# A change to a kernel

A Trainium2 kernel in raw Bass for eight cores. Each change is traced through the code before it is run; then its result is given, and at the end why.

## The inputs

From the reference program:

~~~python
kernel_name = 'mk_lm_tower_d1_tok_ids512_r4_b547d7'
~~~

The reference program's inputs, by name, type and shape, before any split over the cores:

~~~text
x: int32 [32, 512]
L0_tok_emb_weight: float32 [125, 128]
L0_tok_conv_weight: float32 [128, 1, 2]
L0_attn_attention_weights: float32 [128, 128]
L0_ffn_Ins_tk: float32 [1, 16, 128]
L0_ffn_gate_w: float32 [128, 8]
L0_ffn_expert_w: float32 [8, 128, 128]
L0_ffn_expert_b: float32 [8, 128]
L0_ffn_gamma_w: float32 [8, 128]
L0_ffn_beta_w: float32 [8, 128, 128]
L0_ffn_rmod_w: float32 [128, 8]
~~~

## The kernel

This version passes the check below. Parts that the changes do not touch are left out, as marked.

~~~python
import concourse.bass as bass
from concourse import mybir
from contextlib import ExitStack
def tower_kernel(
    nc: bass.Bass,
    tokens: bass.AP,
    emb_weight: bass.AP,
    conv_weight: bass.AP,
    attn_weight: bass.AP,
    instructions: bass.AP,
    gate_weight: bass.AP,
    expert_weight: bass.AP,
# ... lines 13 to 17 left out
):
# ... lines 19 to 23 left out
    AX = mybir.AxisListType
    B, S = tokens.shape
    V, D = emb_weight.shape
    E = gate_weight.shape[1]
    NI = instructions.shape[1]
    P = 128
    J = S // P
# ... lines 31 to 45 left out
    with ctx:
# ... lines 47 to 63 left out
        gate_w = sb("gate_w", [P, E], fp32)
        gate_hi = sb("gate_hi", [P, E], fp16)
        gate_lo = sb("gate_lo", [P, E], fp16)
# ... lines 67 to 70 left out
        expert_b = sb("expert_b", [E, D], fp32)
        beta_w = sb("beta_w", [P, E, D], fp32)
# ... lines 73 to 77 left out
        mean_of = sb("mean_of", [P, E * (P + 1)], fp32)
        own_column = sb("own_column", [E, P], fp32)
        gam_of = sb("gam_of", [E, P], fp32)
# ... lines 81 to 84 left out
        bias_row = sb("bias_row", [P, D], fp32)
# ... lines 86 to 96 left out
        weight_top = sb("weight_top", [P, 3], fp32)
        bias_max = sb("bias_max", [P, 1], fp32)
        bias_top = sb("bias_top", [P, 1], fp32)
# ... lines 100 to 103 left out
        inv_step = sb("inv_step", [P, 5], fp32)
# ... lines 105 to 113 left out
        ident = sb("ident", [P, P], fp32)
        centre = sb("centre", [P, P], fp32)
# ... lines 116 to 171 left out
        ps_y = [bank(f"ps_y{n}") for n in range(2)]
        ps_o = [bank(f"ps_o{n}") for n in range(2)]
# ... lines 174 to 176 left out
        ps_embed = [ps_a, ps_o[0], ps_o[1], ps_b]
        ps_tokens = [ps_y[0], ps_y[1], ps_y[0], ps_y[1]]
# ... lines 179 to 185 left out
        loaded = {n: sem(f"loaded_{n}") for n in ("emb", "conv", "attn", "gate", "expert", "bias", "beta", "small")}
# ... lines 187 to 192 left out
        consts_made = sem("consts_made")
        pool_setup = sem("pool_setup")
        dve_setup = sem("dve_setup")
        ident16_made = sem("ident16_made")
        sixteenth_made = sem("sixteenth_made")
        rows_cleared = sem("rows_cleared")
        rows_made = sem("rows_made")
# ... lines 200 to 215 left out
        means_out = sem("means_out")
        mean_cleared = sem("mean_cleared")
        mean_masked = sem("mean_masked")
        gam_ready = sem("gam_ready")
        scales_ready = sem("scales_ready")
        centre_made = sem("centre_made")
        gate_mm = sem("gate_mm")
        expert_mm = sem("expert_mm")
        expert_hi_done = sem("expert_hi_done")
# ... lines 225 to 230 left out
        gate_ready = sem("gate_ready")
        experts_ready = sem("experts_ready")
        gam_y_ready = sem("gam_y_ready")
        bias_scaled = sem("bias_scaled")
# ... lines 235 to 238 left out
        h_relu = sem("h_relu")
# ... lines 240 to 249 left out
        phi_done = sem("phi_done")
# ... lines 251 to 253 left out
        exp_done = sem("exp_done")
# ... lines 255 to 264 left out
        h2lo_done = sem("h2lo_done")
# ... lines 266 to 288 left out
        def y_slot(b, j):
            i = b * J + j
            first = SPARE_FROM * J
            if i < first:
                return ps_y, i - 1
            if i % 2:
                return ps_s, (i - 2 if i - 2 > first else None)
            return ps_y, (i - 2 if i - 2 >= first else first - 1)
        block = ctx.enter_context(nc.Block())
        @block.sync
        def _(sp):
            sp.dma_start(emb[0:112, :], emb_weight[0:112, :]).then_inc(loaded["emb"], 16)
            sp.dma_start(emb[112:V, :], emb_weight[112:V, :]).then_inc(loaded["emb"], 16)
            sp.dma_start(attn_w[:, :], attn_weight).then_inc(loaded["attn"], 16)
            sp.dma_start(gate_w[:, :], gate_weight).then_inc(loaded["gate"], 16)
            sp.dma_start(ins_w[:, :], instructions[0, :, :]).then_inc(loaded["small"], 16)
            sp.dma_start(gamma_w[:, :], gamma_weight).then_inc(loaded["small"], 16)
            sp.dma_start(rmod_w[:, :], rmod_weight).then_inc(loaded["small"], 16)
            sp.dma_start(expert_b[:, :], expert_bias).then_inc(loaded["bias"], 16)
            sp.dma_start(expert_w[:, :, :], expert_weight.rearrange("e l d -> l e d")).then_inc(loaded["expert"], 16)
            sp.dma_start(beta_w[:, :, :], beta_weight.rearrange("e h d -> h e d")).then_inc(loaded["beta"], 16)
            for b in range(B - 1):
                for pair in range(J // 2):
                    sp.wait_ge(finished[b][pair], 2)
                sp.dma_start(out_rows[b, :, :, :], out_sb[b][:, :, :]).then_inc(out_stored, 16)
            for half in range(2):
                js = slice(half * J // 2, (half + 1) * J // 2)
                sp.wait_ge(finished[B - 1][half], 2)
                sp.dma_start(out_rows[B - 1, :, js, :], out_sb[B - 1][:, js, :]).then_inc(out_stored, 16)
            sp.wait_ge(out_stored, 16 * (B + 1))
        @block.tensor
        def _(pe):
            def keep_warm(bank, count):
# ... lines 322 to 331 stand in the diff
                pe.wait_ge(one_made, 1)
                pe.wait_ge(loaded["conv"], 16)
                for k in range(2):
                    last = nc.tensor.transpose(ps_o[0][:, k:k + 1], conv[:, k:2 * D:2], one[:, :])
                last.then_inc(conv_mm, 1)
            def spread_conv_max():
                pe.wait_ge(ident_made, 1)
                pe.wait_ge(conv_max_found, 1)
                nc.tensor.transpose(ps_s[0][:, 0:P], conv_max[:, :].to_broadcast([P, P]), ident[:, :])\
                  .then_inc(conv_max_mm, 1)
            def spread_emb_max():
                pe.wait_ge(emb_max_found, 1)
                nc.tensor.transpose(ps_o[1][:, 0:V], emb_max[0:V, :].to_broadcast([V, P]), ident[0:V, 0:V])\
                  .then_inc(emb_max_mm, 1)
            def spread_taps():
                pe.wait_ge(taps_split, 1)
                for part, columns in enumerate((taps_hi, taps_lo)):
                    for k in range(2):
                        at = (2 * part + k) * D
                        last = nc.tensor.matmul(ps_s[1][0:V, at:at + D], columns[:, k:k + 1].to_broadcast([P, V]),
                                                ident16[:, :], start=True, stop=True)
                last.then_inc(taps_mm, 1)
            def spread_attn_max():
                pe.wait_ge(taps_split, 1)
                pe.wait_ge(attn_max_found, 1)
# ... lines 357 to 366 stand in the diff
                pe.wait_ge(onehot_ready[2], 1)
                pe.wait_ge(onehot_ready[3], 1)
                pe.wait_ge(sixteenth_made, 1)
                pe.wait_ge(loaded["small"], 48)
                nc.tensor.matmul(ps_y[0][:, 0:P], ins_w[:, :], sixteenth[:, :], start=True, stop=True)\
                  .then_inc(means_mm, 1)
                nc.tensor.transpose(ps_y[1][:, 0:E], gamma_w[:, :], ident[0:E, 0:E]).then_inc(means_mm, 1)
            def mean_products():
                pe.wait_ge(means_out, 2)
                nc.tensor.matmul(ps_y[1][:, 0:E], ins_mean[:, :], rmod_w[:, :], start=True, stop=True)
                nc.tensor.matmul(ps_y[1][:, E:2 * E], ins_mean[:, :], gamma_t[:, :], start=True, stop=True)
                nc.tensor.matmul(ps_y[1][0:E, P:2 * P], gamma_t[:, :], ins_mean[:, :], start=True, stop=True)\
# ... lines 379 to 394 stand in the diff
            def bias_products():
# ... lines 396 to 410 stand in the diff
                if b == 0:
                    pe.wait_ge(table_ready, 1)
                for part in range(2):
                    if b == 0 and part == 1:
                        pe.wait_ge(table_ready, 2)
                    for j in range(J):
                        for tap in range(2):
                            toks = onehot[b][0:V, tap + j:tap + j + J * (P - 1) + 1:J]
                            last = nc.tensor.matmul(ps_embed[b][:, j * D:(j + 1) * D], toks,
                                                    (table_hi, table_lo)[part][0:V, tap, :],
                                                    start=(part == 0 and j == 0 and tap == 0),
                                                    stop=(part == 1 and j == J - 1 and tap == 1))
                last.then_inc(h_mm, 1)
            def turn_u1(b):
                if b == 0:
                    pe.wait_ge(h_relu, 2)
                else:
                    pe.wait_ge(plo_done, b)
                for j in range(J):
                    pe.wait_ge(u1_done[b], j + 1)
                    last = nc.tensor.transpose(ps_a[:, j * P:(j + 1) * P], u1[b][:, j, 0:D], ident[:, :])
                last.then_inc(t_mm, 1)
            def project(b):
                if b == 0:
                    pe.wait_ge(attn_ready, 1)
                pe.wait_ge(utlo_done, b + 1)
                for n, (w, u) in enumerate(((attn_hi, uT_hi), (attn_hi, uT_lo), (attn_lo, uT_hi))):
                    last = nc.tensor.matmul(ps_a[:, :], w[:, :], u[b][:, :], start=(n == 0), stop=(n == 2))
                last.then_inc(p_mm, 1)
            def scores(b, t):
# ... lines 441 to 458 stand in the diff
                for t in range(J):
                    last = nc.tensor.matmul(o, probs[b % 2][:, t, s * P:(s + 1) * P], u1[b][:, t, 0:D + 1],
                                            start=(t == 0), stop=(t == J - 1))
                last.then_inc(o_mm, 1)
            def turn_h2(b, half):
                if half == 0:
                    if b == 0:
                        pe.wait_ge(h_relu, 2 * B)
                    elif b < B - 1:
                        pe.wait_ge(acc_init, b)
                    else:
                        pe.wait_ge(plo_done, B)
                pe.wait_ge(h2_done, b * 2 + half + 1)
                for j in range(half * J // 2, (half + 1) * J // 2):
                    last = nc.tensor.transpose(ps_ffn[b][:, j * P:(j + 1) * P], h2[b][:, j, :], ident[:, :])
                last.then_inc(h2_mm, 1)
            def gate(b):
                if b == 0:
                    pe.wait_ge(gate_ready, 1)
                pe.wait_ge(h2lo_done, b + 1)
                for j in range(J):
                    rows = slice(j * P, (j + 1) * P)
                    for n, (h, w) in enumerate(((h2T_hi, gate_hi), (h2T_hi, gate_lo), (h2T_lo, gate_hi))):
                        last = nc.tensor.matmul(ps_ffn[b][:, j * E:(j + 1) * E], h[b][:, rows], w[:, :],
# ... lines 483 to 489 stand in the diff
            def bias_rows(b):
                if b == 0:
                    pe.wait_ge(bias_ready, 1)
                pe.wait_ge(ct_done, b + 1)
                nc.tensor.matmul(ps_ffn[b][:, :], cT[b][:, :], bias_blocks[:, :, :], start=True, stop=True)\
                  .then_inc(b_mm, 1)
            def experts(b, j, half):
# ... lines 497 to 503 stand in the diff
                elif before >= 0:
                    if half:
                        pe.wait_ge(y_odd_done, before + 1)
                    else:
                        pe.wait_ge(acc_step[before % 2], (before // 2 + 1) * HE)
                rows = slice(j * P, (j + 1) * P)
                es = slice(half * HE, (half + 1) * HE)
                for n, (h, w) in enumerate(((h2T_hi, expert_hi), (h2T_hi, expert_lo), (h2T_lo, expert_hi))):
                    last = nc.tensor.matmul(banks[half][:, :], h[b][:, rows], w[:, es, :],
                                            start=(n == 0), stop=(n == 2))
                last.then_inc(y_odd_mm if half else y_even_mm, 1)
            pe.wait_ge(warm_made, 1)
# ... lines 516 to 518 left out
            spread_conv_max()
            keep_warm(ps_b, 1)
            spread_rows(0)
            spread_emb_max()
            spread_rows(1)
            keep_warm(ps_b, 1)
            spread_taps()
            keep_warm(ps_b, 4)
            embed(0)
            spread_attn_max()
            spread_rows(2)
            embed(1)
            spread_rows(3)
# ... lines 532 to 563 stand in the diff
            experts(0, 0, 0)
            turn_u1(3)
            scores(2, 0)
            experts(0, 0, 1)
            attend(1, 0)
            attend(1, 1)
            attend(1, 2)
            turn_combine(0)
            attend(1, 3)
            bias_rows(0)
            scores(2, 1)
            project(3)
            turn_h2(1, 0)
# ... lines 577 to 635 left out
        def _(act):
            act.dma_start(conv[:, :], conv_weight.rearrange("d o k -> o (d k)")).then_inc(loaded["conv"], 16)
# ... lines 638 to 640 left out
            def one_hot_on_scalar(b):
                act.wait_ge(tokens_made, 1)
                act.wait_ge(rows_mm, b + 1)
                nc.scalar.activation(off[b][0:V, :], ps_y[b % 2][0:V, :], ACT.Abs, bias=minus_id[0:V, 0:1])\
# ... lines 645 to 648 left out
            def attn_out():
                act.wait_ge(loaded["attn"], 16)
                act.wait_ge(attn_scaled, 1)
                nc.scalar.activation(attn_hi[:, :], attn_w[:, :], ACT.Copy, scale=inv_step[:, 0:1])\
                  .then_inc(attn_hi_done, 1)
            def means_copy():
                act.wait_ge(means_mm, 1)
                nc.scalar.activation(ins_mean[:, :], ps_y[0][:, 0:P], ACT.Copy).then_inc(means_out, 1)
                act.wait_ge(means_mm, 2)
                nc.scalar.activation(gamma_t[:, :], ps_y[1][:, 0:E], ACT.Copy).then_inc(means_out, 1)
            def experts_hi(half):
                act.wait_ge(scales_ready, 1)
                act.wait_ge(expert_mm, half + 1)
                es = slice(half * HE, (half + 1) * HE)
                centred = ps_y[half][:, :].rearrange("p (e d) -> p e d", e=HE)
                nc.scalar.activation(expert_hi[:, es, :], centred, ACT.Copy, scale=inv_step[:, 2:3])
                nc.scalar.activation(expert_lifted[:, es, :], centred, ACT.Copy, scale=inv_step[:, 2:3])\
                  .then_inc(expert_hi_done, 1)
            def relu(b):
# ... lines 668 to 671 left out
                for half in range(halves):
                    js = slice(half * J // halves, (half + 1) * J // halves)
                    nc.scalar.activation(h1[b][:, js, :],
                                         ps_embed[b][:, :].rearrange("p (j d) -> p j d", j=J)[:, js, :], ACT.Relu,
                                         scale=h_scale[:, 0:1]).then_inc(h_relu, 2 // halves)
# ... lines 677 to 684 left out
            def p_hi(b):
                act.wait_ge(p_mm, b + 1)
                nc.scalar.activation(pT_hi[b][:, :], ps_a[:, :], ACT.Copy, scale=PROJ_SCALE).then_inc(phi_done, 1)
            def tanh(b, t):
                i = b * J + t
                act.wait_ge(s_mm, i + 1)
                if i >= 4:
                    act.wait_ge(exp_done, i // 2 - 1)
                nc.scalar.activation(th[t // 2][:, t % 2, :], ps_s[t % 2][:, :], ACT.Tanh, scale=unscale[:, 0:1])\
                  .then_inc(tanh_done, 1)
            def exp(b, pair):
# ... lines 696 to 698 left out
                nc.scalar.activation(probs[b % 2][:, 2 * pair:2 * pair + 2, :], th[pair][:, :, :], ACT.Exp)\
                  .then_inc(exp_done, 1)
# ... lines 701 to 710 left out
            def y_out(b, j):
                i = b * J + j
                if j == 0:
                    act.wait_ge(pick_step, b * PICK + PICK_Y)
                act.wait_ge(y_odd_mm, i + 1)
                if i >= 8:
                    act.wait_ge(halves_done, i - 7)
                for n in range(HE):
                    y = y_slot(b, j)[0][1][:, n * D:(n + 1) * D]
                    last = nc.scalar.activation(y_odd[i // 2 % 4][:, i % 2, n, :], y, ACT.Copy,
                                                scale=combine_y[b][:, j, HE + n:HE + n + 1])
                last.then_inc(y_odd_done, 1)
            one_hot_on_scalar(0)
            one_hot_on_scalar(1)
            relu(0)
# ... lines 726 to 731 stand in the diff
            tanh(0, 0)
            tanh(0, 1)
            norm_1(1)
# ... lines 735 to 741 stand in the diff
            norm_1(2)
            experts_hi(0)
            u1_hi(2)
            norm_1(3)
            tanh(1, 0)
            experts_hi(1)
            tanh(1, 1)
            h2_hi(0)
            p_hi(2)
            exp(1, 0)
            tanh(1, 2)
            tanh(1, 3)
            gate_exp(0)
# ... lines 755 to 796 left out
        def _(dve):
            count = [0]
            def link(ins):
                count[0] += 1
                ins.then_inc(dve_setup, 1)
                dve.wait_ge(dve_setup, count[0])
            def powers(cols):
                link(nc.vector.tensor_scalar(step_of[:, cols].bitcast(i32), step_of[:, cols].bitcast(i32),
                                             EXPONENT_BITS, None, ALU.bitwise_and))
                link(nc.vector.reciprocal(inv_step[:, cols], step_of[:, cols]))
            def measure_emb():
                dve.wait_ge(loaded["emb"], 32)
                nc.vector.tensor_reduce(emb_max[0:V, :], emb[0:V, :], AX.X, ALU.max, apply_absolute_value=True)\
                  .then_inc(emb_max_found, 1)
            def measure_conv():
                dve.wait_ge(conv_mm, 1)
                nc.vector.tensor_reduce(conv_max[:, :], ps_o[0][:, 0:2], AX.X, ALU.max, apply_absolute_value=True)\
                  .then_inc(conv_max_found, 1)
            def quant_conv():
                dve.wait_ge(conv_max_mm, 1)
                link(nc.vector.tensor_reduce(quant_top[:, 1:2], ps_s[0][:, 0:P], AX.X, ALU.max))
                link(nc.vector.tensor_scalar(quant_step[:, 1:2], quant_top[:, 1:2], 1.0 / QMAX, None, ALU.mult))
                link(nc.vector.reciprocal(quant_inv[:, 1:2], quant_step[:, 1:2]))
            def quant_emb():
                dve.wait_ge(emb_max_mm, 1)
                link(nc.vector.tensor_reduce(quant_top[:, 0:1], ps_o[1][:, 0:V], AX.X, ALU.max))
                link(nc.vector.tensor_scalar(quant_step[:, 0:1], quant_top[:, 0:1], 1.0 / QMAX, None, ALU.mult))
                link(nc.vector.reciprocal(quant_inv[:, 0:1], quant_step[:, 0:1]))
            def split_taps():
                nc.vector.tensor_scalar(taps_coarse[:, :], ps_o[0][:, 0:2], quant_inv[:, 1:2], COARSE * ROUND,
                                        ALU.mult, ALU.add)
                link(nc.vector.tensor_scalar(taps_round[:, :], ps_o[0][:, 0:2], quant_inv[:, 1:2], ROUND,
                                             ALU.mult, ALU.add))
                link(nc.vector.tensor_scalar(taps_hi[:, :], taps_coarse[:, :], COARSE * ROUND, None, ALU.subtract))
                nc.vector.scalar_tensor_tensor(taps_lo[:, :], taps_round[:, :], ROUND, taps_hi[:, :],
                                               ALU.subtract, ALU.subtract).then_inc(taps_split, 1)
            def quantize_emb():
                link(nc.vector.tensor_scalar(emb_q[0:V, :], emb[0:V, :], quant_inv[0:V, 0:1], ROUND,
# ... lines 835 to 838 left out
            def make_table():
                dve.wait_ge(taps_mm, 1)
                rows = emb_q[0:V, :].unsqueeze(1).to_broadcast([V, 2, D])
# ... lines 842 to 845 left out
            def measure_attn():
                dve.wait_ge(loaded["attn"], 16)
                nc.vector.tensor_reduce(weight_max[:, 0:1], attn_w[:, :], AX.X, ALU.max, apply_absolute_value=True)\
                  .then_inc(attn_max_found, 1)
            def measure_gate():
                dve.wait_ge(loaded["gate"], 16)
                nc.vector.tensor_reduce(weight_max[:, 1:2], gate_w[:, :], AX.X, ALU.max, apply_absolute_value=True)\
                  .then_inc(weight_max_found, 1)
            def measure_experts():
                dve.wait_ge(loaded["expert"], 16)
                nc.vector.tensor_reduce(weight_max[:, 2:3], expert_w[:, :, :], AX.XY, ALU.max,
                                        apply_absolute_value=True).then_inc(weight_max_found, 1)
            def scale_attn():
                dve.wait_ge(attn_max_mm, 1)
                link(nc.vector.tensor_reduce(weight_top[:, 0:1], ps_s[0][:, 0:P], AX.X, ALU.max))
                link(nc.vector.tensor_scalar(step_of[:, 0:1], weight_top[:, 0:1], 1.0 / LIFT, TINY,
                                             ALU.mult, ALU.max))
                powers(slice(0, 1))
                nc.vector.tensor_scalar(unscale[:, 0:1], step_of[:, 0:1], 1.0 / (LIFT * LIFT * PROJ_SCALE),
                                        None, ALU.mult).then_inc(attn_scaled, 1)
            def make_scales():
                dve.wait_ge(h_scaled, 1)
# ... lines 868 to 874 stand in the diff
                powers(slice(1, 4))
                nc.vector.tensor_scalar(unscale[:, 1:3], step_of[:, 1:3], step_of[:, 3:4], LIFT / H_LIFT,
                                        ALU.mult, ALU.mult)
                nc.vector.tensor_scalar(unscale[:, 3:4], inv_step[:, 3:4], H_LIFT / LIFT, None, ALU.mult)\
                  .then_inc(scales_ready, 1)
            def split_attn():
                dve.wait_ge(attn_hi_done, 1)
                nc.vector.scalar_tensor_tensor(attn_lo[:, :], attn_w[:, :], inv_step[:, 0:1], attn_hi[:, :],
                                               ALU.mult, ALU.subtract).then_inc(attn_ready, 1)
# ... lines 884 to 891 stand in the diff
                dve.wait_ge(consts_made, 1)
                nc.vector.tensor_copy(router_gamma[:, :], ps_y[1][:, 0:E])
                link(nc.vector.tensor_copy(gam[:, :], ps_y[1][:, E:2 * E]))
                nc.vector.tensor_tensor(gam_of[:, :], ps_y[1][0:E, P:2 * P], own_column[:, :], ALU.mult)\
                  .then_inc(gam_ready, 1)
            def scale_gam():
                dve.wait_ge(scales_ready, 1)
                dve.wait_ge(gam_ready, 1)
                nc.vector.tensor_scalar(gam_y[:, :], gam[:, :], unscale[:, 2:3], None, ALU.mult)\
# ... lines 901 to 914 stand in the diff
                  .then_inc(bias_scaled, 1)
            def one_hot(b):
                dve.wait_ge(tokens_made, 1)
                dve.wait_ge(rows_mm, b + 1)
                nc.vector.tensor_scalar(onehot[b][0:V, 1:S + 1], ps_y[b % 2][0:V, :], vocab_id[0:V, 0:1], None,
                                        ALU.is_equal).then_inc(onehot_ready[b], 1)
            def stats_1(b):
                for j in range(J):
                    if b == 0 and j % (J // 2) == 0:
                        dve.wait_ge(h_relu, 1 + 2 * j // J)
                    elif j == 0:
                        dve.wait_ge(h_relu, 2 * b + 2)
                    last = nc.vector.bn_stats(stats1[b][:, j, :], h1[b][:, j, :])
                last.then_inc(st1_done, 1)
            def aggregate_1(b):
                dve.wait_ge(st1_done, b + 1)
                nc.vector.memset(idle[:, b:b + 1], 0.0)
                for j in range(J):
                    last = nc.vector.bn_aggr(mv1[b][:, j, :], stats1[b][:, j, :])
                last.then_inc(mv1_done, 1)
# ... lines 935 to 937 left out
            def shift_1(b):
                dve.wait_ge(rstd1_done, b + 1)
                nc.vector.scalar_tensor_tensor(shift1[b][:, :], mv1[b][:, :, 0], -1.0, rstd1[b][:, :],
                                               ALU.mult, ALU.mult).then_inc(shift1_done[b], 1)
# ... lines 942 to 950 left out
            def p_lo(b):
                dve.wait_ge(phi_done, b + 1)
                nc.vector.scalar_tensor_tensor(pT_lo[b][:, :], ps_a[:, :], PROJ_SCALE, pT_hi[b][:, :],
                                               ALU.mult, ALU.subtract).then_inc(plo_done, 1)
            def invert_sums(b, half):
                dve.wait_ge(o_mm, b * J + half * 2 + 2)
                nc.vector.reciprocal(inv_z[b][:, half, :], ps_o[half][:, D::O_STEP]).then_inc(invz_done, 1)
            def residual(b, half):
                dve.wait_ge(invz_done, b * 2 + half + 1)
                for n in range(2):
                    last = nc.vector.scalar_tensor_tensor(
                        h2[b][:, 2 * half + n, :], ps_o[half][:, n * O_STEP:n * O_STEP + D], inv_z[b][:, half, n:n + 1],
                        h1[b][:, 2 * half + n, :], ALU.mult, ALU.add)
                last.then_inc(h2_done, 1)
            def stats_2(b):
                dve.wait_ge(h2_done, b * 2 + 2)
                for j in range(J):
                    last = nc.vector.bn_stats(stats2[b][:, j, :], h2[b][:, j, :])
                last.then_inc(st2_done, 1)
            def aggregate_2(b):
                dve.wait_ge(st2_done, b + 1)
                nc.vector.memset(idle[:, B + b:B + b + 1], 0.0)
                for j in range(J):
                    last = nc.vector.bn_aggr(mv2[b][:, j, :], stats2[b][:, j, :])
                last.then_inc(mv2_done, 1)
            def h2_lo(b):
                dve.wait_ge(h2hi_done, b + 1)
                nc.vector.scalar_tensor_tensor(h2T_lo[b][:, :], ps_ffn[b][:, :], unscale[:, 3:4], h2T_hi[b][:, :],
                                               ALU.mult, ALU.subtract).then_inc(h2lo_done, 1)
            def routing(b, n):
                def over(x):
                    return x.unsqueeze(2).to_broadcast([P, J, E])
                def every_tile(x):
                    return x.unsqueeze(1).to_broadcast([P, J, E])
                if n > 1 and n != 5:
                    dve.wait_ge(route, b * ROUTE + n - 1)
                if n == 1:
                    dve.wait_ge(g_mm, b + 1)
                    dve.wait_ge(gate_scaled, b + 1)
                    ins = nc.vector.tensor_tensor(routed("gated", b),
                                                  ps_ffn[b][:, 0:J * E].rearrange("p (j e) -> p j e", j=J),
                                                  over(gate_scale[b][:, :]), ALU.mult)
                elif n == 2:
                    ins = nc.vector.tensor_tensor(routed("logits", b), routed("gated", b), every_tile(router_gamma[:, :]),
                                                  ALU.add)
                elif n == 3:
                    ins = nc.vector.tensor_reduce(top1[b][:, :], routed("logits", b), AX.X, ALU.max)
                elif n == 4:
                    ins = nc.vector.tensor_tensor(below[b][:, :, :], routed("logits", b), over(top1[b][:, :]),
                                                  ALU.subtract)
                elif n == 5:
                    ins = nc.vector.tensor_tensor(routed("below", b), routed("logits", b), over(top1[b][:, :]),
                                                  ALU.subtract)
                elif n == 6:
                    ins = nc.vector.scalar_tensor_tensor(routed("rank1", b), routed("below", b), 0.0,
                                                         first_wins[:, :, :], ALU.is_equal, ALU.mult)
                elif n == 7:
                    ins = nc.vector.tensor_reduce(best1[b][:, :], routed("rank1", b), AX.X, ALU.max)
                elif n == 8:
                    ins = nc.vector.tensor_tensor(pick1[b][:, :, :], routed("rank1", b), over(best1[b][:, :]),
                                                  ALU.is_equal)
                elif n == 9:
                    ins = nc.vector.scalar_tensor_tensor(routed("rest", b), pick1[b][:, :, :], MASKED,
                                                         routed("below", b), ALU.mult, ALU.add)
                elif n == 10:
                    ins = nc.vector.tensor_reduce(top2[b][:, :], routed("rest", b), AX.X, ALU.max)
                elif n == 11:
                    ins = nc.vector.tensor_tensor(routed("tied2", b), routed("rest", b), over(top2[b][:, :]),
                                                  ALU.is_equal)
                elif n == 12:
                    ins = nc.vector.tensor_tensor(routed("rank2", b), routed("tied2", b), first_wins[:, :, :], ALU.mult)
                elif n == 13:
                    ins = nc.vector.tensor_reduce(best2[b][:, :], routed("rank2", b), AX.X, ALU.max)
                else:
                    ins = nc.vector.tensor_tensor(routed("pick2", b), routed("rank2", b), over(best2[b][:, :]),
                                                  ALU.is_equal)
                ins.then_inc(route, 1)
            def softmax_sum(b):
                dve.wait_ge(gexp_done, b + 1)
                nc.vector.tensor_reduce(expo_sum[b][:, :], expo[b][:, :, :], AX.X, ALU.add).then_inc(zsum_done, 1)
# ... lines 1031 to 1033 left out
            def combine_weights(b, n):
                if n > 1:
                    dve.wait_ge(pick_step, b * PICK + n - 1)
                if n == 1:
                    dve.wait_ge(route, (b + 1) * ROUTE)
                    ins = nc.vector.tensor_tensor(routed("picks", b), pick1[b][:, :, :], routed("pick2", b), ALU.add)
                elif n == 2:
                    dve.wait_ge(prob_step, (b + 1) * PROB)
                    ins = nc.vector.tensor_tensor(combine_y[b][:, :, :], routed("picks", b), prob_y[b][:, :, :],
                                                  ALU.mult)
                elif n == 3:
                    ins = nc.vector.tensor_tensor(
                        cpack[b][:, :, :].rearrange("p j (h e) -> p j h e", h=2)[:, :, :, 0:E],
                        routed("picks", b).unsqueeze(2).to_broadcast([P, J, 2, E]),
                        prob_lift[b][:, :, :].unsqueeze(2).to_broadcast([P, J, 2, E]), ALU.mult)
                elif n == 4:
                    ins = nc.vector.tensor_tensor(routed("combine", b), routed("picks", b), prob_lift[b][:, :, :],
                                                  ALU.mult)
                else:
                    ins = nc.vector.tensor_tensor(cpack[b][:, :, E:2 * E], routed("combine", b), cpack[b][:, :, 0:E],
# ... lines 1054 to 1081 left out
            nc.vector.memset(mean_of[:, :], 0.0).then_inc(mean_cleared, 1)
# ... lines 1083 to 1086 left out
            quant_emb()
            quantize_emb()
            make_table()
            make_h_scale()
            measure_attn()
            scale_attn()
            stats_1(0)
            aggregate_1(0)
            split_attn()
            one_hot(2)
            one_hot(3)
            norm_1_on_vector(0)
            stats_1(1)
# ... lines 1100 to 1107 stand in the diff
            stats_1(3)
            aggregate_1(3)
# ... lines 1110 to 1130 stand in the diff
            routing(0, 3)
            routing(0, 4)
            routing(0, 5)
            routing(0, 6)
            routing(0, 7)
            softmax_sum(0)
            routing(0, 8)
            softmax_inv(0)
            routing(0, 9)
            routing(0, 10)
            routing(0, 11)
            routing(0, 12)
            routing(0, 13)
# ... lines 1144 to 1306 left out
        def _(pool):
            count = [0]
            def link(ins):
                count[0] += 1
                ins.then_inc(pool_setup, 1)
                pool.wait_ge(pool_setup, count[0])
            def make_consts():
                link(nc.gpsimd.memset(ident[:, :], 0.0))
                nc.gpsimd.affine_select(out=ident[:, :], in_=ident[:, :], compare_op=ALU.not_equal, fill=1.0, base=0,
                                        pattern=[[-1, P]], channel_multiplier=1).then_inc(ident_made, 1)
                pool.wait_ge(ident_made, 1)
                nc.gpsimd.tensor_copy(ident16[:, :], ident[:, :]).then_inc(ident16_made, 1)
# ... lines 1319 to 1322 left out
                for b in range(B):
                    last = nc.gpsimd.memset(onehot[b][:, 0:1], 0.0)
                last.then_inc(tokens_made, 1)
                pool.wait_ge(y_loaded, 16)
                pool.wait_ge(rows_cleared, 1)
                nc.gpsimd.tensor_scalar(y_row[0:B, :], y[:, :], float(V - 1), -1.0, ALU.min, ALU.max)\
                  .then_inc(rows_made, 1)
                nc.gpsimd.tensor_scalar(centre[:, :], ident[:, :], 1.0 / D, None, ALU.subtract)\
                  .then_inc(centre_made, 1)
# ... lines 1332 to 1337 left out
                link(nc.gpsimd.memset(own_column[:, :], 0.0))
# ... lines 1339 to 1344 left out
                link(nc.gpsimd.affine_select(out=in_block[:, :], in_=in_block[:, :], compare_op=ALU.is_ge, fill=0.0,
# ... lines 1346 to 1349 left out
                for b in range(B):
                    nc.gpsimd.memset(cpack[b][:, :, :], 0.0)
                    last = nc.gpsimd.memset(u1[b][:, :, D:D + 4], 1.0)
                last.then_inc(consts_made, 1)
            def mask_means():
                pool.wait_ge(mean_cleared, 1)
                pool.wait_ge(means_out, 1)
                nc.gpsimd.tensor_copy(mean_of[:, :].rearrange("p (e c) -> p e c", e=E)[:, :, 0:P:E],
                                      ins_mean[:, :].rearrange("p (e c) -> p e c", e=E)).then_inc(mean_masked, 1)
            def experts_lo(half):
                pool.wait_ge(expert_hi_done, half + 1)
# ... lines 1361 to 1363 left out
            def split_bias():
                pool.wait_ge(bias_scaled, 1)
                lift_bias = inv_step[:, 4:5].to_broadcast([P, D])
                nc.gpsimd.tensor_tensor(bias_lifted[:, :], bias_row[:, :], lift_bias, ALU.mult)
                link(nc.gpsimd.tensor_tensor(bias_hi[:, :], bias_row[:, :], lift_bias, ALU.mult))
                link(nc.gpsimd.tensor_tensor(bias_taken[:, :], bias_hi[:, :], minus_lo[:, :].to_broadcast([P, D]),
                                             ALU.mult))
                link(nc.gpsimd.tensor_tensor(bias_part[:, :], bias_lifted[:, :], bias_taken[:, :], ALU.add))
                nc.gpsimd.tensor_tensor(bias_blocks[:, :, :], bias_part[:, :].unsqueeze(1).to_broadcast([P, J, D]),
                                        in_block[:, :].unsqueeze(2).to_broadcast([P, J, D]), ALU.mult)\
# ... lines 1374 to 1381 left out
            def rstd_2(b):
# ... lines 1383 to 1387 left out
                if b == 0:
                    pool.wait_ge(scales_ready, 1)
                pool.wait_ge(rstd2_done, b + 1)
                nc.gpsimd.tensor_tensor(gate_scale[b][:, :], rstd2[b][:, :], unscale[:, 1:2].to_broadcast([P, J]),
                                        ALU.mult).then_inc(gate_scaled, 1)
            def over(x):
                return x.unsqueeze(2).to_broadcast([P, J, E])
            def probabilities(b):
# ... lines 1396 to 1404 left out
                step(nc.gpsimd.tensor_tensor(expo_gam[b][:, :, :], expo[b][:, :, :],
                                             gam_y[:, :].unsqueeze(1).to_broadcast([P, J, E]), ALU.mult))
# ... lines 1407 to 1421 left out
                    pool.wait_ge(finished[b - 2][j // 2], 2)
                pool.wait_ge(halves_done, i + tiles)
                nc.gpsimd.tensor_tensor(odd_sum[pair % 4][:, j % 2:j % 2 + tiles, :], halves[:, :, 0, :],
                                        halves[:, :, 1, :], ALU.add).then_inc(odd_added, tiles)
            def finish_on_pool(b, j, tiles):
                i = b * J + j
                js = slice(j, j + tiles)
                for n in range(tiles):
                    pool.wait_ge(acc_step[(j + n) % 2], (i // 2 + 1) * HE)
                pool.wait_ge(odd_added, i + tiles)
                nc.gpsimd.tensor_tensor(out_sb[b][:, js, :], acc[b][:, js, :],
                                        odd_sum[i // 2 % 4][:, j % 2:j % 2 + tiles, :], ALU.add)\
                  .then_inc(finished[b][j // 2], tiles)
# ... lines 1435 to 1443 stand in the diff
            rstd_2(0)
            probabilities(0)
            rstd_2(1)
            probabilities(1)
            add_odd(0, 0, 2)
            finish_on_pool(0, 0, 2)
            rstd_2(2)
            add_odd(0, 2, 2)
            probabilities(2)
            rstd_2(3)
            finish_on_pool(0, 2, 2)
            add_odd(1, 0, 2)
            add_odd(1, 2, 2)
# ... lines 1457 to 1492 left out
~~~

## The check

Each version is built for the chip and then run in the instruction-level simulator with its race detector on. The run must end, and the outputs must be finite and agree with the reference within bounds. A version can fail by a data race, a semaphore race, a deadlock, NaN or inf, wrong values, a read of memory that it has not written, or a refusal by the build. The simulator fills memory that was never written with NaN and refuses most reads of bytes that still belong to an earlier tile.

## Change 1, to the kernel above

~~~diff
--- before.py
+++ after.py
@@ -322,10 +322,11 @@
                 for n in range(count):
                     nc.tensor.matmul(bank[:, 0:256], warm[:, 0:P], warm[:, 0:256], start=True, stop=True)
             def spread_rows(b):
-                pe.wait_ge(ident16_made, 1)
+                if b == 0:
+                    pe.wait_ge(ident16_made, 1)
+                    pe.wait_ge(rows_made, 1)
                 if b >= 2:
                     pe.wait_ge(onehot_ready[b - 2], 1)
-                pe.wait_ge(rows_made, 1)
                 nc.tensor.matmul(ps_y[b % 2][0:V, :], ident16[:, b:b + 1].to_broadcast([P, V]), y_row[:, :],
                                  start=True, stop=True).then_inc(rows_mm, 1)
             def turn_conv():
@@ -357,10 +358,10 @@
                 nc.tensor.transpose(ps_s[0][:, 0:P], weight_max[:, 0:1].to_broadcast([P, P]), ident[:, :])\
                   .then_inc(attn_max_mm, 1)
             def spread_weight_max():
-                pe.wait_ge(means_out, 2)
+                pe.wait_ge(h_relu, 4)
                 pe.wait_ge(weight_max_found, 2)
                 for n in range(2):
-                    last = nc.tensor.transpose(ps_y[0][:, n * P:(n + 1) * P],
+                    last = nc.tensor.transpose(ps_o[0][:, n * P:(n + 1) * P],
                                                weight_max[:, n + 1:n + 2].to_broadcast([P, P]), ident[:, :])
                 last.then_inc(weight_max_mm, 1)
             def instruction_means():
@@ -379,16 +380,16 @@
                   .then_inc(means_mm, 1)
             def centre_gate():
                 pe.wait_ge(centre_made, 1)
-                pe.wait_ge(gam_ready, 1)
-                nc.tensor.matmul(ps_y[1][:, 0:E], centre[:, :], gate_w[:, :], start=True, stop=True)\
+                pe.wait_ge(scales_ready, 1)
+                nc.tensor.matmul(ps_o[0][:, 2 * P:2 * P + E], centre[:, :], gate_w[:, :], start=True, stop=True)\
                   .then_inc(gate_mm, 1)
             def centre_experts(half):
-                pe.wait_ge(loaded["expert"], 16)
-                pe.wait_ge(centre_made, 1)
                 if half:
-                    pe.wait_ge(gate_ready, 1)
+                    pe.wait_ge(gam_ready, 1)
                 else:
-                    pe.wait_ge(scales_ready, 1)
+                    pe.wait_ge(loaded["expert"], 16)
+                    pe.wait_ge(centre_made, 1)
+                    pe.wait_ge(means_out, 2)
                 es = slice(half * HE, (half + 1) * HE)
                 nc.tensor.matmul(ps_y[half][:, :], centre[:, :], expert_w[:, es, :], start=True, stop=True)\
                   .then_inc(expert_mm, 1)
@@ -396,15 +397,15 @@
                 pe.wait_ge(mean_masked, 1)
                 pe.wait_ge(loaded["beta"], 16)
                 pe.wait_ge(loaded["bias"], 16)
-                pe.wait_ge(expert_hi_done, 2)
+                pe.wait_ge(h_relu, 6)
                 for e in range(E):
-                    nc.tensor.matmul(ps_y[0][:, 0:D], mean_of[:, e * P:(e + 1) * P], beta_w[:, e, :], start=(e == 0), stop=False)
+                    nc.tensor.matmul(ps_o[1][:, 0:D], mean_of[:, e * P:(e + 1) * P], beta_w[:, e, :], start=(e == 0), stop=False)
                 pe.wait_ge(gam_ready, 1)
-                nc.tensor.matmul(ps_y[0][:, 0:D], gam_of[:, :], expert_b[:, :], start=False, stop=True)\
+                nc.tensor.matmul(ps_o[1][:, 0:D], gam_of[:, :], expert_b[:, :], start=False, stop=True)\
                   .then_inc(bias_mm, 1)
             def spread_bias_max():
                 pe.wait_ge(bias_max_found, 1)
-                nc.tensor.transpose(ps_y[0][:, 0:P], bias_max[:, :].to_broadcast([P, P]), ident[:, :])\
+                nc.tensor.transpose(ps_o[1][:, D:D + P], bias_max[:, :].to_broadcast([P, P]), ident[:, :])\
                   .then_inc(bias_max_mm, 1)
             def embed(b):
                 pe.wait_ge(onehot_ready[b], 1)
@@ -441,18 +442,20 @@
                 i = b * J + t
                 if i >= 2:
                     pe.wait_ge(tanh_done, i - 1)
-                pe.wait_ge(phi_done, b + 1)
+                if t == 0:
+                    pe.wait_ge(phi_done, b + 1)
                 for n, (u, p) in enumerate(((uT_hi, pT_hi), (uT_lo, pT_hi), (uT_hi, pT_lo))):
-                    if n == 2:
+                    if t == 0 and n == 2:
                         pe.wait_ge(plo_done, b + 1)
                     last = nc.tensor.matmul(ps_s[t % 2][:, :], u[b][:, t * P:(t + 1) * P], p[b][:, :],
                                             start=(n == 0), stop=(n == 2))
                 last.then_inc(s_mm, 1)
             def attend(b, s):
-                pe.wait_ge(exp_done, (b + 1) * J // 2)
+                if s == 0:
+                    pe.wait_ge(exp_done, (b + 1) * J // 2)
                 if s % 2 == 0:
                     if b == 0:
-                        pe.wait_ge(h_relu, 4 + s // 2 * 2)
+                        pe.wait_ge((gate_ready, bias_scaled)[s // 2], 1)
                     else:
                         pe.wait_ge(h2_done, (b - 1) * 2 + 1 + s // 2)
                 o = ps_o[s // 2][:, (s % 2) * O_STEP:(s % 2) * O_STEP + D + 1]
@@ -483,7 +486,8 @@
                                                 start=(n == 0), stop=(n == 2))
                 last.then_inc(g_mm, 1)
             def turn_combine(b):
-                pe.wait_ge(consts_made, 1)
+                if b == 0:
+                    pe.wait_ge(consts_made, 1)
                 pe.wait_ge(pick_step, (b + 1) * PICK)
                 nc.tensor.transpose(ps_ffn[b][:, 0:P // 2].bitcast(fp16),
                                     cpack[b][:, :, :].rearrange("p j c -> p (j c)"), ident16[:, :]).then_inc(ct_mm, 1)
@@ -497,7 +501,8 @@
                 if b == 0 and j == 0:
                     pe.wait_ge(experts_ready, 2)
                     pe.wait_ge(bias_ready, 1)
-                pe.wait_ge(h2lo_done, b + 1)
+                if j == 0:
+                    pe.wait_ge(h2lo_done, b + 1)
                 banks, before = y_slot(b, j)
                 if before is None:
                     pe.wait_ge(tanh_done, B * J)
@@ -532,32 +537,32 @@
             keep_warm(ps_b, 4)
             turn_u1(0)
             embed(2)
+            instruction_means()
+            mean_products()
             project(0)
             embed(3)
+            spread_weight_max()
+            bias_products()
+            centre_gate()
+            centre_experts(0)
+            spread_bias_max()
+            centre_experts(1)
             scores(0, 0)
             scores(0, 1)
             turn_u1(1)
-            instruction_means()
             scores(0, 2)
             scores(0, 3)
             project(1)
-            spread_weight_max()
-            mean_products()
             attend(0, 0)
             attend(0, 1)
-            centre_experts(0)
-            centre_gate()
             turn_u1(2)
             attend(0, 2)
             attend(0, 3)
             scores(1, 0)
             scores(1, 1)
-            centre_experts(1)
-            bias_products()
             turn_h2(0, 0)
             turn_h2(0, 1)
             project(2)
-            spread_bias_max()
             scores(1, 2)
             scores(1, 3)
             gate(0)
@@ -726,6 +731,7 @@
             attn_out()
             relu(1)
             u1_hi(0)
+            means_copy()
             relu(2)
             p_hi(0)
             relu(3)
@@ -735,7 +741,6 @@
             u1_hi(1)
             tanh(0, 2)
             tanh(0, 3)
-            means_copy()
             exp(0, 0)
             p_hi(1)
             exp(0, 1)
@@ -868,7 +873,7 @@
                 link(nc.vector.tensor_scalar(step_of[:, 3:4], h_scale[:, :], H1_STEPS / LIFT, ATTENDED_MAX / LIFT,
                                              ALU.mult, ALU.add))
                 dve.wait_ge(weight_max_mm, 1)
-                link(nc.vector.tensor_reduce(weight_top[:, 1:3], ps_y[0][:, 0:2 * P].rearrange("p (n q) -> p n q", n=2),
+                link(nc.vector.tensor_reduce(weight_top[:, 1:3], ps_o[0][:, 0:2 * P].rearrange("p (n q) -> p n q", n=2),
                                              AX.X, ALU.max))
                 link(nc.vector.tensor_scalar(step_of[:, 1:3], weight_top[:, 1:3], 1.0 / LIFT, TINY,
                                              ALU.mult, ALU.max))
@@ -884,8 +889,8 @@
             def split_gate():
                 dve.wait_ge(scales_ready, 1)
                 dve.wait_ge(gate_mm, 1)
-                link(nc.vector.tensor_scalar(gate_hi[:, :], ps_y[1][:, 0:E], inv_step[:, 1:2], None, ALU.mult))
-                nc.vector.scalar_tensor_tensor(gate_lo[:, :], ps_y[1][:, 0:E], inv_step[:, 1:2], gate_hi[:, :],
+                link(nc.vector.tensor_scalar(gate_hi[:, :], ps_o[0][:, 2 * P:2 * P + E], inv_step[:, 1:2], None, ALU.mult))
+                nc.vector.scalar_tensor_tensor(gate_lo[:, :], ps_o[0][:, 2 * P:2 * P + E], inv_step[:, 1:2], gate_hi[:, :],
                                                ALU.mult, ALU.subtract).then_inc(gate_ready, 1)
             def take_means():
                 dve.wait_ge(means_mm, 3)
@@ -901,14 +906,14 @@
                   .then_inc(gam_y_ready, 1)
             def measure_bias():
                 dve.wait_ge(bias_mm, 1)
-                link(nc.vector.tensor_copy(bias_row[:, :], ps_y[0][:, 0:D]))
+                link(nc.vector.tensor_copy(bias_row[:, :], ps_o[1][:, 0:D]))
                 nc.vector.tensor_reduce(bias_max[:, :], bias_row[:, :], AX.X, ALU.max, apply_absolute_value=True)\
                   .then_inc(bias_max_found, 1)
             def scale_bias():
                 dve.wait_ge(consts_made, 1)
                 nc.vector.tensor_reduce(minus_lo[:, :], lo_rows[:, :, :], AX.XY, ALU.min)
                 dve.wait_ge(bias_max_mm, 1)
-                link(nc.vector.tensor_reduce(bias_top[:, :], ps_y[0][:, 0:P], AX.X, ALU.max))
+                link(nc.vector.tensor_reduce(bias_top[:, :], ps_o[1][:, D:D + P], AX.X, ALU.max))
                 link(nc.vector.tensor_scalar(step_of[:, 4:5], bias_top[:, :], 1.0 / LIFT, TINY, ALU.mult, ALU.max))
                 powers(slice(4, 5))
                 nc.vector.tensor_scalar(unscale[:, 4:5], step_of[:, 4:5], 1.0 / LIFT, None, ALU.mult)\
@@ -1100,8 +1105,13 @@
             aggregate_1(1)
             measure_gate()
             u1_lo(0)
+            shift_1(1)
             measure_experts()
-            shift_1(1)
+            take_means()
+            make_scales()
+            split_gate()
+            measure_bias()
+            scale_bias()
             p_lo(0)
             stats_1(2)
             aggregate_1(2)
@@ -1110,21 +1120,16 @@
             shift_1(2)
             u1_lo(1)
             shift_1(3)
-            make_scales()
-            take_means()
             scale_gam()
             p_lo(1)
             invert_sums(0, 0)
-            split_gate()
             residual(0, 0)
             u1_lo(2)
             invert_sums(0, 1)
             residual(0, 1)
             stats_2(0)
             aggregate_2(0)
-            measure_bias()
             h2_lo(0)
-            scale_bias()
             p_lo(2)
             routing(0, 1)
             routing(0, 2)
@@ -1435,9 +1440,9 @@
             make_consts()
             rstd_1(0)
             rstd_1(1)
+            mask_means()
             rstd_1(2)
             rstd_1(3)
-            mask_means()
             experts_lo(0)
             experts_lo(1)
             split_bias()
~~~

### Trace

1. Hunks in order.
- `spread_rows`: waits on `ident16_made` and `rows_made` only for b = 0.
- `spread_weight_max`: target moves from `ps_y[0]` to `ps_o[0][:, 0:2P]`, with wait `h_relu` 4.
- `centre_gate`: moves from `ps_y[1]` to `ps_o[0][:, 2P:2P+E]`, with wait `scales_ready`.
- `centre_experts`: new waits `means_out` 2 (half 0) and `gam_ready` (half 1).
- `bias_products` and `spread_bias_max`: move from `ps_y[0]` to `ps_o[1]`, with wait `h_relu` 6.
- `scores`, `attend`, `turn_combine`, `experts`: some waits kept only on the first call. `attend(0, s)` now waits on `gate_ready` / `bias_scaled`.
- PE order: the weight preparation runs before `scores(0, 0)`.
- ACT: `means_copy` moves after `u1_hi(0)`.
- DVE: readers follow the new banks. `shift_1(1)`, `take_means`, `make_scales`, `split_gate`, `measure_bias` and `scale_bias` come earlier.
- Pool: `mask_means` moves before `rstd_1(2)`.

2. `spread_rows` is called for 0, 1, 2, 3 in that order on one PE queue. The waits passed at b = 0 hold for the rest, and the WAR on `ps_y[b % 2]` keeps `onehot_ready[b - 2]`. Nothing is lost.

3. `h_relu` counts. `relu` adds `2 // halves` per part, so each batch adds 2. `stats_1` agrees: 1 and 2 for b = 0, then `2 * b + 2`. So 4 means relu(1) has read `ps_o[0]` (`ps_embed[1]`), 6 means relu(2) has read `ps_o[1]`, and 8 means relu(3) has read `ps_b`. The two new waits match their banks.

4. Bank `ps_o[0]`, life by life. embed(1) writes and relu(1) reads, to `h_relu` 4. Then `spread_weight_max` writes columns 0:256, and `make_scales` reads them after `weight_max_mm`. `centre_gate` then writes the same bank at column 256. Could PE collide with the DVE reduce? `scales_ready` comes from the last DVE instruction of `make_scales`, behind the linked reduce, so the read is over. `split_gate` reads 256:256+E twice, the second read incrementing `gate_ready`. `attend(0, 0)` waits on `gate_ready` before its first write. The dropped `h_relu` 4 in `attend` was already passed by PE in `spread_weight_max`. The column range needs 256 + E. Four expert rows of D fill a bank per half, so E is small and the range fits 512 columns.

5. Bank `ps_o[1]`. embed(2) writes and relu(2) reads, to `h_relu` 6. `bias_products` opens one group at 0:D, with E matmuls and then the `gam_of` matmul. No other matmul is issued between its start and its stop, so no `first_mm` clears its bits midway. `measure_bias` copies 0:D in a linked op, then `bias_max_found`; only after that does `spread_bias_max` write D:D+P. `scale_bias` reduces that range, linked, before `bias_scaled`. `attend(0, 2)` waits on `bias_scaled`. The Trainium skill's PSUM page says any two engines on one bank and quadrant collide, even at different columns; here each hand-over is semaphored, so the shared bank is covered.

6. Banks `ps_y[0]` and `ps_y[1]`. `instruction_means` waits on `onehot_ready[2]` and `[3]`, so both banks are free of token rows. ACT reads both in `means_copy`; `means_out` 2 guards `mean_products` on `ps_y[1]` and `centre_experts(0)` on `ps_y[0]`. Is `ps_y[1]` still being read when `centre_experts(1)` overwrites it? `take_means` has three DVE reads, and `gam_ready` sits on the last, behind a linked wait. VectorE is strict FIFO, so the earlier reads are finished. The bias no longer uses `ps_y[0]`, which explains the lost `expert_hi_done` wait. `experts(0, 0, 0)` still waits on `experts_ready` 2. That is produced by Pool's `experts_lo`, which waits on `expert_hi_done` `half + 1`; the incrementing line is left out.

7. Operands of the moved matmuls. `centre_gate` reads `gate_w` and `centre`: `centre_made` is waited on, and `gate_w` is ordered through `measure_gate` (`loaded["gate"]`) to `weight_max_found` 2, which PE waits on. `centre_experts(1)` dropped the load and `centre_made` waits, but half 0 runs first on PE and takes them. `bias_products` keeps `mean_masked`, `beta`, `bias` and `gam_ready`. All of these have writers before their reads.

8. Deadlock walk for PE: turn_u1(0), embed(2), instruction_means, mean_products, project(0), embed(3), spread_weight_max, bias_products, centre_gate, centre_experts(0), spread_bias_max, centre_experts(1), scores(0, 0).
- `mean_products` needs `means_out` 2. ACT reaches `means_copy` after `u1_hi(0)`, which depends on turn_u1(0), already issued. ACT is not stuck at relu(2), because `means_copy` comes first.
- `project(0)` needs `u1_lo(0)`, which on DVE precedes every new wait.
- DVE `shift_1(1)` needs `rstd1_done` 2. Pool runs `rstd_1(1)` before `mask_means`, and that is fed by `aggregate_1(1)`, already done.
- `take_means` needs `means_mm` 3, from `mean_products`, before project(0) on PE.
- `make_scales` needs `weight_max_mm`; its PE producer needs `measure_experts`, earlier on DVE.

9. Continuing. `split_gate` needs `gate_mm`, behind `bias_products`. That needs `mean_masked` (Pool, needing only `means_out` 1 and the early memset), relu(2) (ACT, needing embed(2)) and `gam_ready` (DVE `take_means`, done before `make_scales`). `measure_bias` needs `bias_mm`, issued before the gate. `scale_bias` needs `bias_max_mm`, and PE needs only `bias_max_found` for it. After that `p_lo(0)` runs, and scores(0, 0) waits on `plo_done` 1. No edge points backward.

10. ACT and Pool afterwards. p_hi(0) needs project(0), and relu(3) needs embed(3); both are on PE before any score. `norm_1(1)` has its `shift_1(1)`. Pool's `rstd_1(2)` and `rstd_1(3)` wait on aggregates that DVE reaches after `p_lo(0)`; `experts_lo(0)` follows `experts_hi(0)`, which ACT reaches after `norm_1(2)`. DVE `shift_1(2)` needs `rstd_1(2)`, and Pool has already passed `mask_means`. The chain runs through.

11. Thinned waits. `scores(b, 0)` precedes `scores(b, 1..3)` in all printed calls, so `phi_done` and `plo_done` at t = 0 cover t = 1, 2, 3; at n = 2 the t = 0 trip still waits before using `pT_lo`. The `tanh_done` guard on `ps_s` stays on each trip. `attend` takes `exp_done` `(b + 1) * 2` at s = 0, meaning both pairs; s = 1..3 follow in order. `turn_combine(0)` is the first printed call. `experts` keeps `h2lo_done` at j = 0 for both halves. The late PE calls are left out, so their order is not judged here.

12. Could a wait be met by a different increment? `h_relu`, `means_out` and `weight_max_found` are each raised only by one in-order engine in the printed lines. `dve_setup` counts follow trace order, so the moved DVE blocks renumber consistently.

13. Weighing: no fault was found in the printed lines. The riskiest new access is `attend(0, 0)` overwriting `ps_o[0]` while `split_gate` may read it, closed by `pe.wait_ge((gate_ready, bias_scaled)[s // 2], 1)`. The next is `centre_experts(1)` over `take_means`, closed by `pe.wait_ge(gam_ready, 1)`. The forecast is that the version passes.

Verdict before the run: it passes the check (chance of passing: 91 in 100).

### Result

The version passed the check.

## Why change 1 passed

A near version deadlocked:

~~~text
DeadlockException: Deadlock detected!
simulate(): machine quiescent with 22 timeline(s) still parked — deadlock:
  core 0 I-1012: parked on SemWait { wait: SyncWait { sync_type: semaphore, id: 183, ant_name: Some("phi_done"), wait_mode: sem_ge_imm, wait_value: Some(1), wait_reg: None }, receive_overhead_ns: 7 }
  core 0 I-1570: parked on SemWait { wait: SyncWait { sync_type: semaphore, id: 165, ant_name: Some("mv1_done"), wait_mode: sem_ge_imm, wait_value: Some(3), wait_reg: None }, receive_overhead_ns: 35 }
[cut]
~~~

From that version to this one:

~~~diff
--- before.py
+++ after.py
@@ -538,20 +538,20 @@
             turn_u1(0)
             embed(2)
+            instruction_means()
+            mean_products()
+            project(0)
+            embed(3)
             spread_weight_max()
             bias_products()
-            project(0)
             centre_gate()
             centre_experts(0)
             spread_bias_max()
             centre_experts(1)
-            embed(3)
             scores(0, 0)
             scores(0, 1)
             turn_u1(1)
-            instruction_means()
             scores(0, 2)
             scores(0, 3)
             project(1)
-            mean_products()
             attend(0, 0)
             attend(0, 1)
@@ -732,4 +732,5 @@
             relu(1)
             u1_hi(0)
+            means_copy()
             relu(2)
             p_hi(0)
@@ -741,5 +742,4 @@
             tanh(0, 2)
             tanh(0, 3)
-            means_copy()
             exp(0, 0)
             p_hi(1)
@@ -1106,6 +1106,11 @@
             measure_gate()
             u1_lo(0)
+            shift_1(1)
             measure_experts()
-            shift_1(1)
+            take_means()
+            make_scales()
+            split_gate()
+            measure_bias()
+            scale_bias()
             p_lo(0)
             stats_1(2)
@@ -1114,14 +1119,9 @@
             aggregate_1(3)
             shift_1(2)
-            measure_bias()
-            scale_bias()
             u1_lo(1)
             shift_1(3)
-            make_scales()
-            take_means()
             scale_gam()
             p_lo(1)
             invert_sums(0, 0)
-            split_gate()
             residual(0, 0)
             u1_lo(2)
@@ -1441,7 +1441,7 @@
             rstd_1(0)
             rstd_1(1)
+            mask_means()
             rstd_1(2)
             rstd_1(3)
-            mask_means()
             experts_lo(0)
             experts_lo(1)
~~~

Order inside the in-order queues is where this change could most easily have broken. PE now runs the weight preparation before `scores(0, 0)`. `bias_products` stops at `pe.wait_ge(mean_masked, 1)` and later at `pe.wait_ge(gam_ready, 1)`. The first needs `instruction_means()`, through `means_out` 1, and the second needs `mean_products()` as well. Both calls now stand ahead of it, with `project(0)` also ahead. `means_copy()` follows `u1_hi(0)` on ACT, `take_means()` precedes `p_lo(0)` on DVE, and `mask_means()` precedes `rstd_1(2)` on Pool.

The near version had none of those placements. PE stood in `bias_products()` with `project(0)` and `instruction_means()` behind it. ACT's `p_hi(0)` therefore got no `p_mm`, so `phi_done` stayed below 1, and I-1012, likely DVE's `p_lo(0)`, parked. `aggregate_1(2)` lay behind it, so I-1570, likely Pool's `rstd_1(2)`, parked on `mv1_done` 3. `mask_means()` lay behind that, so `mean_masked` never came and the ring closed. Even without the Pool link, `mean_masked` needs `means_out`, whose source was behind the blocked wait.

The rule comes from the code: a wait cannot be met by work queued behind it. The message confirms two of the links; PE's and ACT's parked lines are not among the printed ones.

The trace in hindsight. Steps 8 to 10 decided it: they place `mean_products` before `project(0)`, `mask_means` ahead of `rstd_1(2)`, and `take_means` before `p_lo(0)`, the links missing in the near version. Step 13 ranks a PSUM overwrite first, while the near run shows queue order to be the demonstrated risk; steps 8 to 10 had closed that. Step 10 took the waits of `rstd_1` from unprinted lines; the near message's `mv1_done` wait of 3 supports it. Step 6 left the increment of `experts_ready` unseen, and step 11 the later PE calls; the pass settles both for this simulator run only. A run on the chip: not run.

To carry over. When work is moved earlier on one in-order queue, follow each of its waits to the producing call on every other queue, and check that no producer sits behind a wait that needs work still queued behind the moved block.
